# A change to a kernel

A Trainium2 kernel in raw Bass. Each change is traced through the code before it is run; then its result is given, and at the end why.

## The inputs

From the reference program:

~~~python
kernel_name = 'mk_vit_tower_d1_tok_img768_r4_cad461'
~~~

The reference program's inputs, by name, type and shape:

~~~text
x: float32 [64, 3, 96, 96]
L0_tok_ln1_g: float32 [768]
L0_tok_ln1_b: float32 [768]
L0_tok_W_lin: float32 [768, 192]
L0_tok_b_lin: float32 [192]
L0_tok_ln2_g: float32 [192]
L0_tok_ln2_b: float32 [192]
L0_tok_pos_embedding: float32 [1, 37, 192]
L0_tok_cls_token: float32 [1, 1, 192]
L0_attn_Wq: float32 [192, 512]
L0_attn_Wk: float32 [192, 512]
L0_attn_Wv: float32 [192, 768]
L0_attn_Wrk: float32 [32, 512]
L0_attn_r_w_bias: float32 [8, 64]
L0_attn_r_r_bias: float32 [8, 64]
L0_attn_Wo: float32 [768, 192]
L0_attn_bo: float32 [192]
L0_ffn_Wg: float32 [192, 8]
L0_ffn_W1: float32 [8, 192, 768]
L0_ffn_b1: float32 [8, 768]
L0_ffn_W2: float32 [8, 768, 192]
L0_ffn_b2: float32 [8, 192]
~~~

## The kernel

This version passes the check below. Parts that the changes do not touch are left out, as marked.

~~~python
from contextlib import ExitStack
import numpy as np
import concourse.bass as bass
from concourse import mybir
F32 = mybir.dt.float32
BF16 = mybir.dt.bfloat16
FP16 = mybir.dt.float16
F32R = mybir.dt.float32r
I32 = mybir.dt.int32
ALU = mybir.AluOpType
ACT = mybir.ActivationFunctionType
AX = mybir.AxisListType
B, C, IMG, PATCH = 64, 3, 96, 16
NH = IMG // PATCH
D = 192
T = NH * NH + 1
H, K, V, F = 8, 64, 96, 32
R = 2 * T - 1
E, HID = 8, 4 * D
CAP = int(1.25 * B * T * 2 / E)
EPS = 1e-5
IPG = 3
G = IPG * T
NG = -(-B // IPG)
STEPS = NG // 2
ROWS = NG * G
LAST = B * T - (NG - 1) * G
G2 = 2 * G
KD = D // 2
HB = H // 2
WIDE = 640
SKEW = WIDE - 1
REL_IMG = T * SKEW
SPLIT = 96
PD = C * PATCH * PATCH
PC = PD // 128
XF = NH * PD
TAIL = 4
XW = D + TAIL
NT = -(-CAP // 128)
HALF = CAP // 2
HC = HID // 128
FIRST_HALVES = ((0, 384), (384, CAP))
NQKV = 2 * H * K + H * V
HIGH_BY_DVE = (1, 3)
N_EARLY, N_CONST, N_QKV, N_AW = 5, 16, 12, 13
CHUNKS = NH
HALF_B = B // 2
QKV_PIECES = ((0, 512), (512, 1024), (1024, 1408), (1408, 1792))
GROUPS_A = 10
UNITS = NH * NH // 2
NF = NH // 2
# ... lines 53 to 59 stand in the diff
REPEATS_ACT = ((12, 16), (16, 20))
TILE_BANKS = (4, 5, 6, 2, 7, 0)
FAR = 1024.0
FOLD = 1221
BIG = 1.0e6
def level_step(n):
    return float(WAYS ** (LEVELS - 1 - n)) * 2.0 ** -24
assert NG % 2 == 0 and 36 * WIDE + H * R <= REL_IMG
BLOCKS = ((0, 0), (0, 1), (0, 2), (1, 0), (1, 1))
def head_at(j):
    return j % HB * 2 + j // HB
def is_step(s, n):
    return isinstance(s, int) and s == n
def tile_rows(i):
    return min(128, CAP - 128 * i)
def build(nc, x, ln1_g, ln1_b, W_lin, b_lin, ln2_g, ln2_b, pos_embedding, cls_token,
          Wq, Wk, Wv, Wrk, r_w_bias, r_r_bias, Wo, bo, Wg, W1, b1, W2, b2,
          c_ident, c_block, c_ind, c_pos, c_iota, c_upper, c_real, c_tok, c_blank, out):
    h_dram = nc.dram_tensor("h_tokens", [ROWS, D], F32).ap()
    rel_dram = nc.dram_tensor("rel_scores", [NG * IPG * REL_IMG + WIDE], F32).ap()
    xr_dram = nc.dram_tensor("routed_rows", [ROWS, XW], F32).ap()
    sums = nc.dram_tensor("running_sums", [B * T + NT * 128, D], F32).ap()
    with ExitStack() as ctx:
        def sb(name, shape, dt=F32):
            return ctx.enter_context(nc.sbuf_tensor(name, shape, dt))
        phase = ctx.enter_context(ExitStack())
        def early(name, shape, dt=F32):
            return phase.enter_context(nc.sbuf_tensor(name, shape, dt))
        def sem(name):
            return ctx.enter_context(nc.semaphore(name))
        PS = ctx.enter_context(nc.psum_tensor("PS", [128, 8, 512], F32))
        ident = sb("ident", [128, 128])
        eidx = sb("eidx", [128, E])
        h_all = sb("h_all", [G, NG + 2, D])
        b1s = sb("b1s", [128, 2, HC])
        b2e = sb("b2e", [128, 2, D])
        first = sb("first", [128, 2, NT])
        wsel = sb("wsel", [128, 2, NT])
        wtmp = sb("wtmp", [128, 2, NT])
        gid = sb("gid", [128, E, NT], I32)
        valid = sb("valid", [128, E, NT])
        wh = early("wh", [128, 3, NQKV], F32R)
        wl = early("wl", [128, 2, NQKV], F32R)
        wide = early("wide", [128, (NH // 2) * XF])
        block = early("block", [G, G])
        ind = early("ind", [G, IPG])
        pos_f = early("pos_f", [F, R])
        iota8 = early("iota8", [G, 2, E])
        upper = early("upper", [G, G])
        real = early("real", [G, NG])
        tok = early("tok", [G, NG])
        ones = early("ones", [128, 128])
        zeros = early("zeros", [128, D])
        meanw = early("meanw", [128, 128])
        g1 = early("g1", [128, PC])
        bb1 = early("bb1", [128, PC])
        blin = early("blin", [1, D])
        cB = early("cB", [128, D])
        g2B = early("g2B", [128, D])
        b2B = early("b2B", [128, D])
        xT = early("xT", [128, 3, G2], F32R)
        wrk = early("wrk", [F, H * K])
        rk = early("rk", [128, HB, R])
        rwb = early("rwb", [128, HB])
        rrb = early("rrb", [128, HB])
        wo = early("wo", [128, HC, D])
        boB = early("boB", [G, D])
        wg = early("wg", [KD, 2, E])
        def carve(memory):
            at = [0]
            def piece(parts, n, dt=F32):
                words = n if dt is F32 else n // 2
                a, at[0] = at[0], at[0] + words
                assert at[0] <= memory.shape[1]
                v = memory[0:parts, a:a + words]
                return v if dt is F32 else v.bitcast(dt)
            return piece
        xv = wide[:, :].rearrange("p (j w f) -> p j w f", j=NH // 2, w=NH)
        piece = carve(wide)
        wraw = piece(128, 3 * NQKV).rearrange("p (b n) -> p b n", b=3)
        piece = carve(wide)
# ... lines 141 to 150 left out
        piece = carve(wide)
# ... lines 152 to 155 left out
        piece = carve(wide)
# ... lines 157 to 161 left out
        pos = piece(G, NG * E).rearrange("p (a b) -> p a b", a=NG)
        ohp = piece(G, 2 * NG * E).rearrange("p (a b c) -> p a b c", a=2, b=NG)
        posk = piece(G, 2 * NG)
        above = piece(G, 2 * NG * (NT + 1)).rearrange("p (a b) -> p a b", a=2 * NG)
        ohq = piece(G, 2 * NG * NT).rearrange("p (a b) -> p a b", a=2 * NG)
        ohv = piece(G, 2 * NG * NT, FP16).rearrange("p (n j) -> p n j", n=NT)
        tiles = piece(G, 2 * NG)
        inrow = piece(G, 2 * NG, FP16)
        tfold = piece(128, E * NT)
        tneg = piece(128, E * NT)
        bn1 = early("bn1", [128, NH // 2, NH, 2, 6])
        mv1 = early("mv1", [128, NH // 2, NH, 2])
        ve1 = early("ve1", [128, NH // 2, NH])
        rs1 = early("rs1", [128, NH // 2, NH])
        bnt = early("bnt", [128, NH // 2, NH, 6])
        mvt = early("mvt", [128, NH // 2, NH, 2])
        vet = early("vet", [128, NH // 2, NH])
        rst = early("rst", [128, NH // 2, NH])
        nhalf = early("nhalf", [128, NH])
        xr_all = early("xr_all", [G, NG, XW])
        xn = early("xn", [G, 2, D])
        xn2 = early("xn2", [G, 2, D])
        xnT = early("xnT", [KD, 2, G2])
        st = early("st", [G, 6])
        mv = early("mv", [G, 2, 2])
        ve = early("ve", [G, 2])
        rs = early("rs", [G, 2])
        st2 = early("st2", [G, 6])
        mv2 = early("mv2", [G, 2, 2])
        ve2 = early("ve2", [G, 2])
        rs2 = early("rs2", [G, 2])
        mx = early("mx", [G, 2, H])
        rsum = early("rsum", [G, 2, H])
        rinv = early("rinv", [G, 2, H])
        logit = early("logit", [G, NG, E])
        m1 = early("m1", [G, NG])
        m2 = early("m2", [G, NG])
        i1 = early("i1", [G, NG])
        i2 = early("i2", [G, NG])
        oh = early("oh", [G, 2, NG, E])
        ohb = early("ohb", [G, NG, E])
        tmp8 = early("tmp8", [G, NG, E])
        l2 = early("l2", [G, NG, E])
        ex = early("ex", [G, NG])
        w01 = early("w01", [G, 2, NG])
        prio = early("prio", [G, NG])
        part_id = early("part_id", [128, 1], I32)
        part_bits = early("part_bits", [128, 2], I32)
        part_of = early("part_of", [128, 2])
        group_of = early("group_of", [128, E, WAYS])
        same_group = early("same_group", [128, E * WAYS])
        sums_to = early("sums_to", [128, LEVELS, 128], BF16)
        try_at = early("try_at", [128, LEVELS])
        thr = early("thr", [128, LEVELS])
        cnt = early("cnt", [128, LEVELS])
        cnt_bar = early("cnt_bar", [128, LEVELS])
        sgn_sum = early("sgn_sum", [128, LEVELS])
        enough = early("enough", [128, LEVELS], BF16)
        last_in = early("last_in", [128, 1])
        bars = early("bars", [G, NT + 1])
        tokc = early("tokc", [G, NG])
        tokp = early("tokp", [G, NG])
        slot_no = early("slot_no", [128, E, NT])
        upperb = early("upperb", [G, G], BF16)
        onesb = early("onesb", [G, G], BF16)
        narrow_stage = ExitStack()
        phase.enter_context(narrow_stage)
        narrow = narrow_stage.enter_context(nc.sbuf_tensor("narrow", [128, 60 * D], F32))
        piece = carve(narrow)
        W_raw = piece(128, PC * D).rearrange("p (c d) -> p c d", c=PC)
        W_cen = piece(128, PC * D).rearrange("p (c d) -> p c d", c=PC)
        posB = piece(128, NH * NF * D // 2).rearrange("p (c n) -> p c n", c=NH // 2)
        xTt = piece(128, 2 * 6 * 128).rearrange("p (a c n) -> p a c n", a=2, c=6)
        zt = piece(128, UNITS * D).rearrange("p (j w d) -> p j w d", j=NH // 2, w=NH)
        wsum = piece(128, D)
        wb1 = piece(128, D)
        clsB = piece(64, 2 * D).rearrange("p (a d) -> p a d", a=2)
        clsP = piece(64, D)
        piece = carve(narrow)
# ... lines 241 to 248 stand in the diff
        dest = piece(G, 2 * NG * E * NT, FP16).rearrange("p (e n j) -> p e n j", e=E, n=NT)
        narrow_stage.close()
        woh = early("woh", [128, HC, D], F32R)
        wol = early("wol", [128, HC, D], F32R)
        oTh = early("oTh", [128, 2, HC * G], F32R)
        oTl = early("oTl", [128, 2, HC * G], F32R)
        phase.close()
        w1r = sb("w1r", [128, 3, HID])
        w2r = sb("w2r", [128, HC, D])
        xe = sb("xe", [128, 2, NT, XW])
        w1h = sb("w1h", [128, 3, HID], F32R)
        w1l = sb("w1l", [128, 2, HID], F32R)
        w2hl = sb("w2hl", [128, HC, 2, D], F32R)
        b2w = sb("b2w", [128, NT, D])
        acc = sb("acc", [128, NT, D])
        xeT = sb("xeT", [128, 3, CAP], F32R)
        hTh = sb("hTh", [128, HC, CAP], F32R)
        hTl = sb("hTl", [128, HC, CAP], F32R)
        hf = sb("hf", [128, 2, CAP])
        ye = sb("ye", [128, 2, NT, D])
        s_const = sem("const_loaded")
        s_early = sem("tok_weights_loaded")
        s_x = [[sem(f"x_loaded{j}_{f}") for f in range(2)] for j in range(NH // 2)]
        s_aw = sem("attn_weights_loaded")
        s_set = sem("memsets_done")
        s_setv = sem("dve_consts_done")
        s_gw = sem("gw_done")
        s_mean = sem("colmean_psum")
        s_rkp = sem("rk_psum")
        s_wc = sem("w_centred")
        s_rk = sem("rk_ready")
        s_xrc = [sem(f"routed_rows_copied{g}") for g in range(2)]
        s_cls = sem("cls_ready")
        s_tT = sem("tok_transposed")
        s_tTa = sem("tok_evac_act")
        s_tz = sem("tok_product")
        s_tze = sem("tok_product_used")
        s_v1 = sem("tok_var1")
        s_r1 = sem("tok_rstd1")
        s_v2 = sem("tok_var2")
        s_r2 = sem("tok_rstd2")
        s_tn = sem("tok_normed")
        s_pos = sem("positions_ready")
        s_hb = sem("h_with_bias")
        s_wsel = sem("routing_weights_ready")
        s_ht = sem("tok_rows_ready")
        s_ht_last = sem("last_tok_rows_ready")
        s_brow = sem("bias_row_psum")
        s_cb = sem("bias_row_copied")
        s_ho = [sem(f"tok_rows_stored{j}") for j in range(2)]
        s_wo = sem("output_weights_loaded")
        s_h = sem("h_loaded")
        s_va = sem("ln1_var")
        s_ra = sem("ln1_rstd")
        s_xn = sem("ln1_rows")
        s_xTp = sem("xT_psum")
        s_xTh = sem("xT_high")
        s_xT = sem("xT_ready")
        s_qkv = sem("qkv_weights_loaded")
        s_wh = sem("qkv_weights_high")
        s_wl = sem("qkv_weights_low")
        s_qp = sem("q_psum")
        s_kp = sem("k_psum")
        s_qr = sem("q_for_relative_ready")
        s_q = sem("q_ready")
        s_k = sem("k_ready")
        s_rp = [sem(f"rel_psum{g}") for g in range(2)]
        s_re = [sem(f"rel_evacuated{g}") for g in range(2)]
        s_ro = [sem(f"rel_stored{g}") for g in range(2)]
        s_ri = [sem(f"rel_skewed{g}") for g in range(2)]
        s_vp = [sem(f"v_psum{g}") for g in range(2)]
        s_v = [sem(f"v_ready{g}") for g in range(2)]
        s_sp = [sem(f"scores_psum{g}") for g in range(2)]
        s_sc = [sem(f"scores_compact{g}") for g in range(2)]
        s_sh = [sem(f"scores_shifted{g}") for g in range(2)]
        s_p = [sem(f"probs_ready{g}") for g in range(2)]
        s_ptp = [sem(f"pT_psum{g}") for g in range(2)]
        s_pt = [sem(f"pT_ready{g}") for g in range(2)]
        s_op = [sem(f"o_psum{g}") for g in range(2)]
        s_o = [sem(f"o_ready{g}") for g in range(2)]
        s_otp = [sem(f"oT_psum{g}") for g in range(2)]
        s_oth = [sem(f"oT_high{g}") for g in range(2)]
        s_woh = sem("wo_high")
        s_wol = sem("wo_low")
        s_ot = [sem(f"oT_ready{g}") for g in range(2)]
        s_wop = [sem(f"proj_psum{g}") for g in range(2)]
        s_h1 = [sem(f"h1_ready{g}") for g in range(2)]
        s_vb = [sem(f"ln2_var{g}") for g in range(2)]
        s_rb = [sem(f"ln2_rstd{g}") for g in range(2)]
        s_xr = [sem(f"ln2_rows{g}") for g in range(2)]
        s_xrp = sem("xnT_psum")
        s_xrT = sem("xnT_ready")
        s_lp = sem("logits_psum")
        s_l = sem("logits_ready")
        s_d = sem("gap_ready")
        s_e = sem("gap_exp")
        s_iota = sem("iotas_ready")
        s_ktab = sem("search_tables_ready")
        s_mp = sem("member_prios_ready")
        s_mpr = sem("member_prios_repeated")
        s_tail = sem("row_tails_ready")
        s_mpt = sem("member_prios_psum")
        s_sgn = sem("signs_summed")
        s_enough = sem("enough_ready")
        s_dig = sem("digit_psum")
        s_thr = sem("threshold_ready")
        s_ab = sem("kept_classes_ready")
        s_pre = sem("kept_before_psum")
        s_ohe = sem("choices_by_expert_ready")
        s_hot = sem("slot_one_hots_ready")
        s_tab = sem("slot_table_psum")
        s_gid = sem("slot_table_ready")
        s_xs = sem("routed_rows_stored")
        s_b2w = sem("output_bias_weighted")
        s_xe0 = sem("expert_rows_cleared")
        s_one = [sem(f"tile_gathered{n}") for n in range(NT)]
        s_ex = [sem(f"expert_rows_loaded{p}") for p in range(2)]
        s_eb = [sem(f"expert_biases_loaded{p}") for p in range(2)]
        s_w1r = sem("w1_loaded")
        s_w2r = sem("w2_loaded")
        s_w1h = sem("w1_high")
        s_w1l = sem("w1_low")
        s_w2h = sem("w2_high")
        s_w2l = sem("w2_low")
        s_xep = sem("xeT_psum")
        s_xeh = sem("xeT_high")
        s_xel = sem("xeT_low")
        s_hp = sem("hidden_psum")
        s_hg = sem("hidden_ready")
        s_hl = sem("hidden_low_ready")
        s_yp = sem("y_psum")
        s_ye = sem("y_scaled")
        s_zw = sem("w1_low_zeros")
        s_acc0 = sem("sums_cleared")
        s_ys = sem("y_scattered")
        s_h2 = sem("rows_with_attention_stored")
        s_out = sem("out_started")
        def bc(ap, shape):
            return ap.to_broadcast(shape)
        def heads(bank, n):
            return PS[0:G, bank:bank + 2, :].rearrange("p a (h t) -> p (a h) t", h=HB)[:, :, 0:n]
        def hidden_bank(c):
            return 2 + 2 * (c % 3)
        def both_banks(bank):
            return PS[:, bank:bank + 2, :].rearrange("p a n -> p (a n)")[:, 0:CAP]
        blk = ctx.enter_context(nc.Block())
        @blk.sync
        def _(sp):
            def patches(q):
                for u in range(2):
                    for h in range(2):
                        yield 32 * (2 * u + h), 2 * (q % (CHUNKS // 2)) + u, NF * h
            def load_x(q):
                images = slice(q // (CHUNKS // 2) * HALF_B, (q // (CHUNKS // 2) + 1) * HALF_B)
                for p0, n, w in patches(q):
                    sp.dma_start(wide[p0:p0 + HALF_B, q * (XF // 2):(q + 1) * (XF // 2)],
                                 x[n][images, w * PD:(w + NF) * PD]).then_inc(s_x[q // 2][q % 2], 16)
            sp.dma_start(W_raw[:, :, :], W_lin.rearrange("(c p) d -> p c d", p=128)).then_inc(s_early, 16)
            sp.dma_start(g1[:, :], ln1_g).then_inc(s_early, 16)
            sp.dma_start(bb1[:, :], ln1_b).then_inc(s_early, 16)
            row = lambda ap: ap.rearrange("(a d) -> a d", a=1)
            sp.dma_start(blin[:, :], row(b_lin)).then_inc(s_early, 16)
            sp.dma_start(ident[:, :], c_ident).then_inc(s_early, 16)
            load_x(0)
            load_x(1)
            load_x(2)
            sp.dma_start(g2B[:, :], bc(row(ln2_g), [128, D])).then_inc(s_const, 16)
            sp.dma_start(b2B[:, :], bc(row(ln2_b), [128, D])).then_inc(s_const, 16)
            for q in range(CHUNKS // 2):
                for p0, n, w in patches(q):
                    src = pos_embedding[0, 1 + n * NH + w:1 + n * NH + w + NF, :].rearrange("(a t) d -> a (t d)", a=1)
                    sp.dma_start(posB[p0:p0 + HALF_B, q, :], bc(src, [HALF_B, NF * D])).then_inc(s_const, 16)
            sp.dma_start(clsB[:, 0, :], bc(cls_token[0], [64, D])).then_inc(s_const, 16)
            sp.dma_start(clsB[:, 1, :], bc(pos_embedding[0, 0:1, :], [64, D])).then_inc(s_const, 16)
            sp.dma_start(block[:, :], c_block).then_inc(s_aw, 16)
            sp.dma_start(ind[:, :], c_ind).then_inc(s_aw, 16)
            sp.dma_start(pos_f[:, :], c_pos).then_inc(s_aw, 16)
            sp.dma_start(iota8[:, :, :], c_iota[0:G]).then_inc(s_aw, 16)
            sp.dma_start(eidx[:, :], c_iota[:, 0, :]).then_inc(s_aw, 16)
            sp.dma_start(upper[:, :], c_upper).then_inc(s_aw, 16)
            sp.dma_start(real[:, :], c_real).then_inc(s_aw, 16)
            sp.dma_start(wrk[:, :], Wrk).then_inc(s_aw, 16)
            sp.dma_start(rwb[:, :], r_w_bias).then_inc(s_aw, 16)
            sp.dma_start(rrb[:, :], r_r_bias).then_inc(s_aw, 16)
# ... lines 433 to 560 left out
        def _(pe):
# ... lines 562 to 810 left out
            def member_prios(a, z):
                for g in range(a, z):
                    pe.transpose(PS[:, TILE_BANKS[g // 4], (g % 4) * G:(g % 4 + 1) * G],
                                 mpb[:, g, :, :].rearrange("p e k -> p (e k)"), ident[0:G, 0:G]).then_inc(s_mpt, 1)
# ... lines 815 to 937 left out
        def _(act):
            def qkv_high(n):
                act.wait_ge(s_qkv, 16 * N_QKV)
                a, z = QKV_PIECES[n]
                nc.scalar.copy(wh[:, :, a:z], wraw[:, :, a:z]).then_inc(s_wh, 1)
            for u in range(UNITS):
# ... lines 944 to 946 left out
                nc.scalar.copy(xTt[:, u % 2, :, :].rearrange("p (a c) n -> p a (c n)", a=2),
# ... lines 948 to 951 left out
            def rows_transposed(s):
                act.wait_ge(s_xTp, s + 1)
                nc.scalar.copy(xT[:, 0:2, :].rearrange("p k n -> p (k n)"), PS[:, 2, 0:2 * G2]).then_inc(s_xTh, 1)
            def queries(s, q, bias, done):
                for m in range(HB):
                    if m % 2 == 0:
                        act.wait_ge(s_qp, s * 2 + m // 2 + 1)
                    last = nc.scalar.activation(q[:, m, :], PS[:, 1 - m // 2, (m % 2) * G2:(m % 2 + 1) * G2],
                                                ACT.Identity, bias=bias[:, m:m + 1], scale=K ** -0.5)
                last.then_inc(done, 1)
            def relative(s, g):
                act.wait_ge(s_rp[g], s + 1)
                if not is_step(s, 0):
                    act.wait_ge(s_ro[g], 96 * s)
                nc.scalar.copy(rel[:, g, :].rearrange("p (a n) -> p a n", a=2),
                               PS[0:G, (6, 0)[g]:(8, 2)[g], 0:HB * R]).then_inc(s_re[g], 1)
            def outputs(s, g):
                act.wait_ge(s_otp[g], s + 1)
                nc.scalar.copy(oTh[:, g, :].rearrange("p (a n) -> p a n", a=2),
                               PS[:, (6, 4)[g]:(8, 6)[g], 0:3 * G]).then_inc(s_oth[g], 1)
            def values(s, g):
                act.wait_ge(s_vp[g], s + 1)
                nc.scalar.copy(v_sb[:, g, :].rearrange("p (a n) -> p a n", a=2),
                               PS[0:G, 2 * g:2 * g + 2, 0:HB * V]).then_inc(s_v[g], 1)
            def probs(s, g):
                act.wait_ge(s_sh[g], s + 1)
                nc.scalar.activation(
                    pb[:, g, :].rearrange("p (h i t) -> p h i t", h=H, i=IPG),
                    bc(sc[:, g, :].rearrange("p (h a t) -> p h a t", h=H, a=1), [G, H, IPG, T]),
                    ACT.Exp).then_inc(s_p[g], 1)
            def gate_rows(s):
                act.wait_ge(s_xrp, s + 1)
                nc.scalar.copy(xnT[:, :, :].rearrange("p k n -> p (k n)"), PS[0:KD, 3, 0:2 * G2]).then_inc(s_xrT, 1)
            def logits(s):
                act.wait_ge(s_lp, s + 1)
                nc.scalar.copy(logit[:, bass.ds(2 * s, 2), :],
                               PS[0:G, 3, 0:2 * E].rearrange("p (g e) -> p g e", g=2)).then_inc(s_l, 1)
            def gap_exp(b_, at):
                act.wait_ge(s_d, b_ + 1)
                nc.scalar.activation(ex[:, at], ex[:, at], ACT.Exp).then_inc(s_e, 1)
            def last_step():
                s = STEPS - 1
                logits(s - 1)
                probs(s, 0)
                act.wait_ge(s_sh[1], s + 1)
                nc.scalar.activation(pb[0:T, 1, :].rearrange("p (h i t) -> p h i t", h=H, i=IPG)[:, :, 0, :],
                                     sc[0:T, 1, :].rearrange("p (h t) -> p h t", h=H), ACT.Exp).then_inc(s_p[1], 1)
                outputs(s, 0)
                act.wait_ge(s_otp[1], s + 1)
                nc.scalar.copy(oTh[:, 1, :].rearrange("p (a c n) -> p a c n", a=2, c=3)[:, :, :, 0:T],
                               PS[:, 4:6, 0:3 * G].rearrange("p a (c n) -> p a c n", c=3)[:, :, :, 0:T]
                               ).then_inc(s_oth[1], 1)
                gap_exp(0, slice(0, EARLY))
                gate_rows(s)
                logits(s)
                act.wait_ge(s_mp, 1)
                for a, z in REPEATS_ACT:
                    nc.scalar.copy(mpb[:, a:z], bc(mp[:, a:z, :].rearrange("p g (e a) -> p g e a", a=1),
                                                   [G, z - a, E, WAYS])).then_inc(s_mpr, 1)
                gap_exp(1, slice(EARLY, NG))
            rows_transposed(0)
            qkv_high(2)
            qkv_high(3)
            act.wait_ge(s_aw, 16 * N_AW)
            def step(s):
                before_ = not is_step(s, 0)
                if before_:
                    probs(s - 1, 0)
                if before_ and not is_step(s, 1):
                    logits(s - 2)
                queries(s, qr, rrb, s_qr)
                queries(s, qw, rwb, s_q)
                if before_:
                    probs(s - 1, 1)
                relative(s, 0)
                relative(s, 1)
                for g in range(2):
                    if before_:
                        outputs(s - 1, g)
                    values(s, g)
                rows_transposed(s + 1)
                if before_:
                    gate_rows(s - 1)
            step(0)
            act.wait_ge(s_wo, 16)
            nc.scalar.copy(woh[:, :, :], wo[:, :, :]).then_inc(s_woh, 1)
            step(1)
# ... lines 1039 to 1044 stand in the diff
                last = nc.scalar.copy(mp_act[:, (t - BY_DVE) * G:(t - BY_DVE + n) * G], PS[:, bank, 0:n * G])
            last.then_inc(s_mpr, 1)
            act.wait_ge(s_mpr, 3)
            for n in range(LEVELS):
                if n == 0:
# ... lines 1050 to 1056 stand in the diff
                    nc.scalar.copy(ohe[:, :, :, :], oh[:, :, :, :].rearrange("p k g e -> p e k g")).then_inc(s_ohe, 1)
            def w1_high(e):
                act.wait_ge(s_w1r, e * 64 + 64)
                if not is_step(e, 0):
                    act.wait_ge(s_hp, e * HC + HC)
                nc.scalar.copy(w1h[:, :, :], w1r[:, :, :]).then_inc(s_w1h, 1)
            def rows_high(e):
                act.wait_ge(s_xep, e + 2)
                for k in (1, 0):
                    nc.scalar.copy(xeT[:, k, :], both_banks(2 * k)).then_inc(s_xeh, 1)
            def w2_high(e, first):
                act.wait_ge(s_w2r, e * 16 + 16)
                if not first:
                    act.wait_ge(s_yp, e * NT)
                nc.scalar.copy(w2hl[:, :, 0, :], w2r[:, :, :]).then_inc(s_w2h, 1)
            def expert(e, p, i2):
                w2_high(e, False)
                act.wait_ge(s_eb[p], i2 * 32 + 32)
                for c in range(HC):
                    act.wait_ge(s_hp, e * HC + HC + c + 1)
                    src = PS[:, hidden_bank(c):hidden_bank(c) + 2, 0:HALF]
                    act.wait_ge(s_hl, e * HC + HC + c - 1)
                    last = nc.scalar.activation(hf[:, c % 2, :].rearrange("p (a n) -> p a n", a=2), src, ACT.Gelu,
                                                bias=b1s[:, p, c:c + 1])
                    if c not in HIGH_BY_DVE:
                        last = nc.scalar.activation(hTh[:, c, :].rearrange("p (a n) -> p a n", a=2), src, ACT.Gelu,
                                                    bias=b1s[:, p, c:c + 1])
                    last.then_inc(s_hg, 1)
                    if c == 1:
                        act.wait_ge(s_wsel, e + 1)
                        for n in range(NT):
                            last = nc.scalar.activation(b2w[:, n, :], b2e[:, p, :], ACT.Copy,
                                                        scale=wsel[:, p, n:n + 1])
                        last.then_inc(s_b2w, 1)
            def first_rows_high(half):
                a, z = FIRST_HALVES[half]
                act.wait_ge(s_xep, half + 1)
                for k in (1, 0):
                    nc.scalar.copy(xeT[:, k, a:z], PS[:, 2 * k + half, 0:z - a]).then_inc(s_xeh, 1)
            def first_expert():
                act.wait_ge(s_eb[0], 32)
                nc.scalar.activation(hf[:, 0, 0:1], b1s[:, 0, 0:1], ACT.Gelu)
                first_rows_high(0)
                for half, (a, z) in enumerate(FIRST_HALVES):
                    for c in range(HC):
                        act.wait_ge(s_hp, half * HC + c + 1)
                        src = PS[:, hidden_bank(c) + half, 0:z - a]
                        if c >= 2:
                            act.wait_ge(s_hl, half * HC + c - 1)
                        last = nc.scalar.activation(hf[:, c % 2, a:z], src, ACT.Gelu, bias=b1s[:, 0, c:c + 1])
                        if c not in HIGH_BY_DVE:
                            last = nc.scalar.activation(hTh[:, c, a:z], src, ACT.Gelu, bias=b1s[:, 0, c:c + 1])
                        last.then_inc(s_hg, 1)
                        if half == 0 and c == 3:
                            first_rows_high(1)
                        if half == 1 and c == 1:
                            act.wait_ge(s_wsel, 1)
                            for n in range(NT):
                                last = nc.scalar.activation(b2w[:, n, :], b2e[:, 0, :], ACT.Copy,
                                                            scale=wsel[:, 0, n:n + 1])
                            last.then_inc(s_b2w, 1)
            w1_high(0)
            w2_high(0, True)
            first_expert()
            rows_high(1)
            w1_high(1)
            with act.Fori(0, E // 2 - 1) as i:
                for p in (1, 0):
                    e = i * 2 + 2 - p
                    expert(e, p, i + 1 - p)
                    rows_high(e + 1)
                    w1_high(e + 1)
            expert(E - 1, 1, E // 2 - 1)
        @blk.vector
        def _(dve):
            v = nc.vector
            def ch(ins):
                dve.drain()
            v.memset(ones[:, :], 1.0)
# ... lines 1136 to 1155 left out
            v.tensor_copy(thr[:, 0:1], try_at[:, 0:1]).then_inc(s_ktab, 1)
# ... lines 1157 to 1357 left out
                outputs_low(s, 0)
                dve.wait_ge(s_oth[1], s + 1)
                part = lambda t: t[:, 1, :].rearrange("p (a c n) -> p a c n", a=2, c=3)[:, :, :, 0:T]
                v.tensor_tensor(part(oTl), PS[:, 4:6, 0:3 * G].rearrange("p a (c n) -> p a c n", c=3)[:, :, :, 0:T],
                                part(oTh).bitcast(F32), ALU.subtract).then_inc(s_ot[1], 1)
                choice_weights(0, before)
                residual(s)
                member_prios(before)
                dve.wait_ge(s_mp, 1)
                for a, z in REPEATS_DVE:
                    repeat_prios(a, z)
                dve.wait_ge(s_l, STEPS)
                first_choice(after)
                second_logit(after)
                choice_weights(1, after)
                member_prios(after)
                dve.wait_ge(s_mp, 4)
                repeat_prios(EARLY, NG)
            def qkv_low(n):
                dve.wait_ge(s_wh, n + 1)
                a, z = QKV_PIECES[n]
                v.tensor_tensor(wl[:, 0, a:z], wraw[:, 0, a:z], wh[:, 0, a:z].bitcast(F32), ALU.subtract)
                v.tensor_tensor(wl[64:128, 1, a:z], wraw[64:128, 2, a:z], wh[64:128, 2, a:z].bitcast(F32),
                                ALU.subtract).then_inc(s_wl, 1)
            for u in range(UNITS):
                j, w = u // NH, u % NH
                q = u // NF
                if u % NF == 0:
                    dve.wait_ge(s_r1, q + 1)
                dve.wait_ge(s_tz, u + 1)
                v.scalar_tensor_tensor(zt[:, j, w, :], PS[:, 4 + u % 4, 0:D], rs1[:, j, w:w + 1], cB[:, :],
                                       ALU.mult, ALU.add).then_inc(s_tze, 1)
                if q + 1 < CHUNKS:
                    if u % NF == 0:
                        ln1_stats(u + 3)
                        ln1_stats(u + 4)
                    if u % NF == 1:
                        ln1_stats(u + 4)
                        ln1_end(q + 1)
                if u % NF == 1 and q > 0:
                    ln2_rows((q - 1) // 2, (q - 1) % 2)
                if u % NF == 2 and u < UNITS - 1:
                    ln2_stats(q // 2, q % 2)
                if u == UNITS - 3:
                    dve.wait_ge(s_h, 32)
                    ln1_var(0)
                if u == UNITS - 2:
                    ln1_rows(0)
                    qkv_low(0)
            qkv_low(1)
            rows_low(0)
            dve.wait_ge(s_rkp, 1)
            v.tensor_copy(rk[:, :, :].rearrange("p m r -> p (m r)"), PS[:, 6, 0:HB * R]).then_inc(s_rk, 1)
            ln2_stats(NH // 2 - 1, 1)
            qkv_low(2)
            qkv_low(3)
            ln2_rows(NH // 2 - 1, 1)
            dve.wait_ge(s_pos, NH // 2)
            dve.wait_ge(s_tn, NH)
            z3 = zt[:, NH // 2 - 1, NF:]
            three = lambda b_: bc(b_[:, :].rearrange("p (a d) -> p a d", a=1), [128, NF, D])
            ch(v.tensor_tensor(z3, z3, three(g2B), ALU.mult))
            v.tensor_tensor(z3, z3, posB[:, NH // 2 - 1, :].rearrange("p (w d) -> p w d", w=NF),
                            ALU.add).then_inc(s_ht_last, 1)
            dve.wait_ge(s_aw, 16 * N_AW)
            dve.wait_ge(s_h, 64)
            step(0)
            dve.wait_ge(s_woh, 1)
            v.tensor_tensor(wol[:, :, :], wo[:, :, :], woh[:, :, :].bitcast(F32), ALU.subtract).then_inc(s_wol, 1)
            v.tensor_copy(upperb[:, :], upper[:, :])
            ch(v.tensor_scalar(tokp[:, :], tok[:, :], float(FOLD), None, ALU.is_ge))
            ch(v.scalar_tensor_tensor(tokc[:, :], tok[:, :], 2.0, tokp[:, :], ALU.mult, ALU.mult))
            ch(v.scalar_tensor_tensor(tokc[:, :], tokp[:, :], FOLD - 2.0, tokc[:, :], ALU.mult, ALU.subtract))
            ch(v.tensor_tensor(tokc[:, :], tokc[:, :], tok[:, :], ALU.add))
            ch(v.scalar_tensor_tensor(tokc[:, :], tokc[:, :], 1.0, real[:, :], ALU.add, ALU.mult))
            step(1)
            dve.wait_ge(s_h, 96)
            with dve.Fori(2, STEPS) as s:
                step(s)
# ... lines 1437 to 1449 stand in the diff
                dve.wait_ge(s_sgn, n + 1)
                v.tensor_tensor(enough[:, n:n + 1], sgn_sum[:, n:n + 1], cnt_bar[:, n:n + 1], ALU.is_le
                                ).then_inc(s_enough, 1)
            dve.wait_ge(s_ktab, 1)
            for n in range(LEVELS):
                search(n)
            dve.wait_ge(s_dig, LEVELS)
            v.tensor_scalar(last_in[:, :], PS[:, 3, 0:1], LEAST, None, ALU.add).then_inc(s_thr, 1)
            dve.wait_ge(s_dig, LEVELS + 1)
            t3 = bc(PS[0:G, 3:4, 128:256].rearrange("p a (e k) -> p a e k", k=WAYS)[:, :, :, 0], [G, NG, E])
            v.tensor_tensor(ab[:, :, 0, :], mp[:, :, :], t3, ALU.is_gt)
            v.tensor_tensor(ab[:, :, 1, :], mp[:, :, :], t3, ALU.is_equal).then_inc(s_ab, 1)
            dve.wait_ge(s_pre, 1)
            pre = PS[0:G, 7, 0:(NG + 1) * 2 * E].rearrange("p (g c e) -> p g c e", g=NG + 1, c=2)
            v.tensor_scalar(na[:, :], pre[:, NG, 0, :], -FAR, None, ALU.add)
            ch(v.scalar_tensor_tensor(posx[:, :, :], pre[:, 0:NG, 0, :], -FAR, ab[:, :, 0, :], ALU.add, ALU.mult))
            ch(v.tensor_tensor(posy[:, :, :], pre[:, 0:NG, 1, :],
                               bc(na[:, :].rearrange("p (a e) -> p a e", a=1), [G, NG, E]), ALU.add))
            ch(v.tensor_tensor(posy[:, :, :], posy[:, :, :], ab[:, :, 1, :], ALU.mult))
            ch(v.tensor_tensor(pos[:, :, :], posx[:, :, :], posy[:, :, :], ALU.add))
            ch(v.tensor_tensor(ohp[:, :, :, :], oh[:, :, :, :],
                               bc(pos[:, :, :].rearrange("p (a g) e -> p a g e", a=1), [G, 2, NG, E]), ALU.mult))
            ch(v.tensor_reduce(posk[:, :], ohp[:, :, :, :].rearrange("p k g e -> p (k g) e"), AX.X, ALU.add))
            ch(v.tensor_tensor(above[:, :, :], bc(posk[:, :].rearrange("p (j a) -> p j a", a=1), [G, 2 * NG, NT + 1]),
                               bc(bars[:, :].rearrange("p (a n) -> p a n", a=1), [G, 2 * NG, NT + 1]), ALU.is_ge))
            v.tensor_tensor(ohq[:, :, :], above[:, :, 0:NT], above[:, :, 1:NT + 1], ALU.subtract)
            ch(v.tensor_reduce(tiles[:, :], above[:, :, 1:NT], AX.X, ALU.add))
            v.scalar_tensor_tensor(inrow[:, :], tiles[:, :], -128.0, posk[:, :], ALU.mult, ALU.add)
            ch(v.tensor_tensor(ohv[:, :, :].rearrange("p n (k g) -> p k g n", k=2),
                               ohq[:, :, :].rearrange("p (k g) n -> p k g n", k=2),
                               bc(tokc[:, :].rearrange("p (a g b) -> p a g b", a=1, b=1), [G, 2, NG, NT]), ALU.mult))
            dve.wait_ge(s_ohe, 1)
            v.tensor_tensor(dest[:, :, :, :],
                            bc(ohe[:, :, :, :].rearrange("p e (a k) g -> p e a (k g)", a=1), [G, E, NT, 2 * NG]),
                            bc(ohv[:, :, :].rearrange("p (a n) j -> p a n j", a=1), [G, E, NT, 2 * NG]), ALU.mult
                            ).then_inc(s_hot, 1)
            dve.wait_ge(s_iota, 2)
            for k in range(2):
                at = slice(k * NG, (k + 1) * NG)
                v.tensor_tensor(onehot[:, :, at], row_no[:, :, at],
                                bc(inrow[:, at].rearrange("p (a j) -> p a j", a=1), [G, 128, NG]), ALU.is_equal
                                ).then_inc(s_hot, 1)
            dve.wait_ge(s_tab, 1)
            tab = PS[:, 0, 0:E * NT]
            ch(v.tensor_scalar(tneg[:, :], tab, -1.0, 0.0, ALU.mult, ALU.max))
            v.tensor_scalar(tfold[:, :], tab, 0.0, float(FOLD), ALU.is_lt, ALU.mult)
            v.scalar_tensor_tensor(tvoid[:, :], tab, 0.0, slot_no[:, :, :].rearrange("p e n -> p (e n)"),
                                   ALU.is_equal, ALU.mult)
            v.tensor_scalar(valid[:, :, :].rearrange("p e n -> p (e n)"), tab, 0.0, None, ALU.not_equal)
            ch(v.scalar_tensor_tensor(tid[:, :], tneg[:, :], 2.0, tab, ALU.mult, ALU.add))
            ch(v.scalar_tensor_tensor(tvoid[:, :], tfold[:, :], -1.0, tvoid[:, :], ALU.add, ALU.add))
            v.tensor_tensor(gid[:, :, :].rearrange("p e n -> p (e n)"), tid[:, :], tvoid[:, :], ALU.add
                            ).then_inc(s_gid, 1)
            def w1_low(e):
                dve.wait_ge(s_w1h, e + 1)
                v.tensor_tensor(w1l[:, 0, :], w1r[:, 0, :], w1h[:, 0, :].bitcast(F32), ALU.subtract)
                v.tensor_tensor(w1l[64:128, 1, :], w1r[64:128, 2, :], w1h[64:128, 2, :].bitcast(F32),
                                ALU.subtract).then_inc(s_w1l, 1)
            def rows_low(e, p):
                dve.wait_ge(s_xeh, e * 2 + 3)
                ch(v.tensor_tensor(xeT[:, 2, :], both_banks(2), xeT[:, 1, :].bitcast(F32), ALU.subtract))
                dve.wait_ge(s_xeh, e * 2 + 4)
                v.tensor_tensor(xeT[0:64, 1, :], both_banks(0)[0:64], xeT[0:64, 0, :].bitcast(F32),
                                ALU.subtract).then_inc(s_xel, 1)
            def routing(e, p, i):
                t = lambda n: xe[:, p, :, D + n]
                ch(v.tensor_scalar(first[:, p, :], t(2), eidx[:, bass.ds(e, 1)], None, ALU.is_equal))
                ch(v.tensor_tensor(wtmp[:, p, :], first[:, p, :], t(0), ALU.mult))
                ch(v.tensor_scalar(first[:, p, :], first[:, p, :], -1.0, 1.0, ALU.mult, ALU.add))
                ch(v.tensor_tensor(wsel[:, p, :], first[:, p, :], t(1), ALU.mult))
                ch(v.tensor_tensor(wsel[:, p, :], wsel[:, p, :], wtmp[:, p, :], ALU.add))
                v.tensor_tensor(wsel[:, p, :], wsel[:, p, :],
                                valid[:, bass.ds(e, 1), :].rearrange("p a n -> p (a n)"), ALU.mult).then_inc(s_wsel, 1)
            def hidden_low(e, p):
                dve.wait_ge(s_w2h, e + 1)
                v.tensor_tensor(w2hl[:, :, 1, :], w2r[:, :, :], w2hl[:, :, 0, :].bitcast(F32), ALU.subtract
                                ).then_inc(s_w2l, 1)
                for c in range(HC):
                    dve.wait_ge(s_hg, e * HC + HC + c + 1)
# ... lines 1529 to 1593 left out
        def _(pool):
# ... lines 1595 to 1626 left out
            def bias(s):
# ... lines 1628 to 1662 left out
            bias(0)
            ln1(1)
            bias(1)
            with pool.Fori(1, STEPS) as s:
                ln1(s + 1)
                bias(s + 1)
# ... lines 1669 to 1773 left out
~~~

## The check

Each version is built for the chip and then run in the instruction-level simulator with its race detector on. The run must end, and the outputs must be finite and agree with the reference within bounds. A version can fail by a data race, a semaphore race, a deadlock, NaN or inf, wrong values, a read of memory that it has not written, or a refusal by the build. The simulator fills memory that was never written with NaN and refuses most reads of bytes that still belong to an earlier tile.

## Change 1, to the kernel above

~~~diff
--- before.py
+++ after.py
@@ -53,7 +53,7 @@
 WAYS, LEVELS = 16, 6
 LEAST = -0.25 - 2.0 ** -24
 HALF_ULP = 2.0 ** -25
-BY_DVE = 12
+BY_DVE = 9
 BY_ACT = NG - BY_DVE
 EARLY = NG - 2
 REPEATS_DVE = ((0, 6), (6, 12))
@@ -241,8 +241,8 @@
         onehot = piece(G, 2 * NG * 128, FP16).rearrange("p (n j) -> p n j", n=128)
         row_no = piece(G, 2 * NG * 128, FP16).rearrange("p (n j) -> p n j", n=128)
         ohe = piece(G, 2 * NG * E, FP16).rearrange("p (e k g) -> p e k g", e=E, k=2)
-        junk_v = piece(128, BY_DVE * G, BF16)
-        junk_a = piece(128, BY_ACT * G, BF16)
+        junk_v = piece(128, BY_DVE * G + 1, BF16)
+        junk_a = piece(128, BY_ACT * G + 1, BF16)
         mp_act = piece(128, BY_ACT * G)
         tid = piece(128, E * NT)
         tvoid = piece(128, E * NT)
@@ -1039,6 +1039,9 @@
             with act.Fori(2, STEPS) as s:
                 step(s)
             last_step()
+            act.wait_ge(s_mpt, 12)
+            nc.scalar.copy(mp_act[:, 0:3 * G].rearrange("p (a n) -> p a n", a=3),
+                           PS[:, TILE_BANKS[0]:TILE_BANKS[0] + 3, 3 * G:4 * G])
             for n, bank in ((4, TILE_BANKS[3]), (4, TILE_BANKS[4]), (2, TILE_BANKS[5])):
                 t = 4 * TILE_BANKS.index(bank)
                 act.wait_ge(s_mpt, t + n)
@@ -1050,7 +1053,7 @@
                     act.wait_ge(s_ktab, 1)
                 else:
                     act.wait_ge(s_thr, n)
-                nc.scalar.activation(junk_a[:, :], mp_act[:, :], ACT.Sign, bias=thr[:, n:n + 1], scale=-1.0,
+                nc.scalar.activation(junk_a[:, 0:BY_ACT * G], mp_act[:, :], ACT.Sign, bias=thr[:, n:n + 1], scale=-1.0,
                                      accum_out=sgn_sum[:, n:n + 1]).then_inc(s_sgn, 1)
                 if n == 0:
                     act.wait_ge(s_mp, 4)
@@ -1437,13 +1440,13 @@
             last_step()
             def search(n):
                 if n == 0:
-                    dve.wait_ge(s_mpt, BY_DVE)
+                    dve.wait_ge(s_mpt, 12)
                 else:
                     dve.wait_ge(s_dig, n)
                     v.tensor_tensor(thr[:, n:n + 1], PS[:, 3, 0:1], try_at[:, n:n + 1], ALU.add).then_inc(s_thr, 1)
                     dve.wait_ge(s_thr, n)
-                ch(v.tensor_scalar(junk_v[:, :].rearrange("p (a n) -> p a n", a=BY_DVE // 4),
-                                   PS[:, TILE_BANKS[0]:TILE_BANKS[0] + BY_DVE // 4, 0:4 * G], thr[:, n:n + 1], None, ALU.is_gt, ALU.add,
+                ch(v.tensor_scalar(junk_v[:, 0:BY_DVE * G].rearrange("p (a n) -> p a n", a=3),
+                                   PS[:, TILE_BANKS[0]:TILE_BANKS[0] + 3, 0:3 * G], thr[:, n:n + 1], None, ALU.is_gt, ALU.add,
                                    accum_out=cnt[:, n:n + 1]))
                 ch(v.tensor_scalar(cnt_bar[:, n:n + 1], cnt[:, n:n + 1], 2.0, float(BY_ACT * G - 2 * CAP),
                                    ALU.mult, ALU.add))
~~~

### Trace

1. Inventory of the hunks.
   - Constants: `BY_DVE` 12 to 9. `BY_ACT = NG - BY_DVE` then goes from 10 to 13.
   - Carve of `narrow`: `junk_v` and `junk_a` take one extra BF16 element. `mp_act` grows through `BY_ACT`, and `tid`, `tvoid`, `dest` shift.
   - ScalarE: a new wait `s_mpt` >= 12 and a copy from PSUM banks 4, 5, 6, columns 3G:4G, into `mp_act[:, 0:3*G]`.
   - ScalarE search: the output becomes `junk_a[:, 0:BY_ACT * G]`.
   - VectorE search: the wait is the literal 12, the read covers banks 4..6, columns 0:3G, and the output is `junk_v[:, 0:BY_DVE * G]`. `cnt_bar` follows `BY_ACT`.

2. Numbers. T = 37, G = 111, B = 64, so NG = 22 and STEPS = 11. CAP = int(1.25·64·37·2/8) = 740 and NT = 6. EARLY = 20. BY_DVE·G = 999 and BY_ACT·G = 1443, both odd. `piece` takes `n // 2` words for 2-byte types. With +1, `junk_v` is 1000 elements in 500 words and `junk_a` is 1444 elements in 722 words. The slices 0:999 and 0:1443 lie inside, and 999 splits into 3 × 333 for `a=3`.

3. Does the second carve still fit in 60·192 = 11520 words? The nine pieces are all printed:
   - `onehot` 2816, `row_no` 2816, `ohe` 176: 5808.
   - `junk_v` 500: 6308. `junk_a` 722: 7030. `mp_act` 1443: 8473.
   - `tid` 48, `tvoid` 48: 8569. `dest` 2112 FP16 elements = 1056 words: 9625.

   9625 is 1895 words below the assert. Each bitcast starts on a 4-byte word.

4. Do the moved pieces meet a live owner?
   - After `narrow_stage.close()`, `woh`, `wol`, `oTh`, `oTl` take 1152 + 1152 + 1332 + 1332 = 4968 words. If they start where `narrow` starts, they end below 5808, where the first resized piece begins.
   - The first carve puts `zt` at 5568..9024, `wsum` at 9024, `wb1` at 9216, `clsB` at 9408..9792 and `clsP` after it. `mp_act`, now 7030..8473, lies over `zt`, as the former 7029..8139 did.
   - `dest`, now 8569..9625, reaches `clsB` for the first time. `clsB` belongs to the class rows of the token stage. The steps consume `h` through `s_h`, and `dest` is written after every step and the search. The readers of `clsB` stand in left-out lines. The stage order, class rows to stored rows to loaded rows, puts them far earlier.
   - The late buffers: `w1r` to `ye` total about 29140 words, while `wh`, `wl`, `wide` and the small pieces with `xr_all` pass 31900 before `narrow` begins. They do not reach it.

5. Is every group counted once? PE writes group g to `TILE_BANKS[g // 4]`, columns (g%4)·G.
   - Banks 4, 5, 6 hold groups 0-3, 4-7, 8-11.
   - VectorE reads columns 0:333 of each: groups 0,1,2, 4,5,6, 8,9,10. That is 9.
   - The new ScalarE copy reads columns 333:444: groups 3, 7, 11, into `mp_act` 0:333.
   - The loop gives t = 12 to 3G..7G, t = 16 to 7G..11G, and t = 20, n = 2, to 11G..13G.

   Thirteen groups fill 1443 columns with no hole, so Sign reads no unwritten word. Columns up to 444 stay within the 512 of a bank.

6. Does the threshold test still balance? With c members above the threshold in VectorE's part and a in ScalarE's part, Sign(thr − x) sums to 1443 − 2a, ties apart. `cnt_bar` is 2c + 1443 − 1480. `sgn_sum <= cnt_bar` becomes 1443 − 2a <= 2c − 37, so a + c >= 740 = CAP. The constant `float(BY_ACT * G - 2 * CAP)` follows the split. For n = 0, a middle level and n = 5 only `thr[:, n:n+1]` differs. A tie contributes zero on the ScalarE side as before. Which groups sit on which side could matter only for exact ties, and the thresholds carry `LEAST = -0.25 - 2.0 ** -24` in the final form. Their table is left out, but the same comparison already served both sides.

7. Are the rows present when read? `member_prios` increments `s_mpt` once per transpose, and matmuls complete in program order. Value 12 means groups 0..11 have landed if PE goes in ascending order. The old VectorE wait was also 12, and the following ScalarE waits are 16, 20, 22. Keeping `BY_DVE` in the VectorE wait would have given 9, too early for groups 9 and 10. The literal 12 closes that.

8. Does the new copy finish before Sign reads `mp_act`? It has no increment of its own. The third ordinary copy carries `last.then_inc(s_mpr, 1)`, and `act.wait_ge(s_mpr, 3)` follows. `last_step` supplies two increments through `REPEATS_ACT`, this is the third. The ScalarE queue is strict FIFO, and the t = 12 and t = 16 copies rest on the same last increment. The new copy stands in front of them.

9. Can PE overwrite banks 4..6 under the new copy? Any PE work after the search depends on `s_enough`. That depends on `dve.wait_ge(s_sgn, n + 1)`, hence on Sign, hence on the `s_mpr` wait. The release is transitive. The PE lines are left out, but level 0 cannot close without this chain.

10. Do ScalarE and VectorE meet in banks 4..6? Both wait only for `s_mpt` 12. VectorE also waits for `s_ktab`, which it raises itself early on. No semaphore orders the ScalarE copy against `search(0)`. Both accesses are reads, over disjoint columns. The Trainium skill's PSUM page says two engines reading one bank × quadrant at once do collide on the chip. This stays open as a hardware fault. As a memory race it carries no write: no value depends on the order.

11. Is overlap even likely in time? `gap_exp(1, ...)` releases VectorE, which still has the rest of `choice_weights(1, ...)`, `member_prios(after)` and `repeat_prios(EARLY, NG)`. ScalarE goes straight to the 333-element copy, since groups 0..11 were repeated before `dve.wait_ge(s_l, STEPS)`. The copy probably ends before `search(0)` begins. Levels 1 to 5 are behind `s_sgn`, hence after the copy.

12. Operand legality. The ScalarE copy is FP32 PSUM to FP32 SBUF, 128 × 3 × 111 on both sides, with later dimensions stepping inside a partition. VectorE has one PSUM tensor input with a `[P,1]` scalar, and its output matches at 3 × 333. The accumulators keep FP32 `cnt` and `sgn_sum`.

13. Weighing. Space, coverage, counting and completion all close. The riskiest new access is the ScalarE read of banks 4..6 beside the first VectorE search read. It is two reads of disjoint columns, probably apart in time, and the later levels are closed by `dve.wait_ge(s_sgn, n + 1)`. If the checker treats unordered reads of one bank as a conflict, it fails as a bank conflict, which is the main rival. The forecast is a pass, with that reservation.

Verdict before the run: it passes the check (chance of passing: 60 in 100).

### Result

The version failed with a data race.

~~~text
PsumBankConflict: PSUM bank conflict (core 0): DVE READ(PS) and the earlier Activation READ(PS) both use PSUM bank 4, partitions 0-31, and nothing orders them: the earlier instruction is Activation instruction #238 and engine DVE is only synchronized with Activation instructions through #237.
Prior Instruction I-2561 : ACT TensorCopy wait:S[member_prios_psum]>=12 out=[dt.float32@narrow_set+7030:[[11520, 128], [1, 333]]] in=[dt.float32@PS_set+2381:[[4096, 128], [512, 3], [1, 111]]] 
Current Instruction I-3562 : DVE TensorScalarPtr wait:S[member_prios_psum]>=12 out=[dt.bfloat16@narrow_set+11616:[[23040, 128], [1, 999]], dt.float32@cnt_set:[[6, 128], [1, 1]]] in=[dt.float32@PS_set+2048:[[4096, 128], [512, 3], [1, 333]], dt.float32@thr_set:[[6, 128], [1, 1]]] op0=AluOpType.is_gt reverse0=False op1=AluOpType.add reverse1=False apply_transpose=False is_tensor_scalar_addr=False is_scalar_tensor_tensor=False is_tensor_tensor_scan=False negate_second_output=False 
~~~

## Trying a fix

Step 10 found it: Activation #238, the new copy into `narrow_set+7030`, and DVE's level-0 search both wait only for `member_prios_psum` >= 12 and read bank 4. A repair can put a completion increment on that copy and a DVE wait before `search(0)` reads; later levels follow.

~~~diff
--- before.py
+++ after.py
@@ -349,4 +349,5 @@
         s_tail = sem("row_tails_ready")
         s_mpt = sem("member_prios_psum")
+        s_mpc = sem("member_prios_copied")
         s_sgn = sem("signs_summed")
         s_enough = sem("enough_ready")
@@ -1042,5 +1043,5 @@
             act.wait_ge(s_mpt, 12)
             nc.scalar.copy(mp_act[:, 0:3 * G].rearrange("p (a n) -> p a n", a=3),
-                           PS[:, TILE_BANKS[0]:TILE_BANKS[0] + 3, 3 * G:4 * G])
+                           PS[:, TILE_BANKS[0]:TILE_BANKS[0] + 3, 3 * G:4 * G]).then_inc(s_mpc, 1)
             for n, bank in ((4, TILE_BANKS[3]), (4, TILE_BANKS[4]), (2, TILE_BANKS[5])):
                 t = 4 * TILE_BANKS.index(bank)
@@ -1442,4 +1443,5 @@
                 if n == 0:
                     dve.wait_ge(s_mpt, 12)
+                    dve.wait_ge(s_mpc, 1)
                 else:
                     dve.wait_ge(s_dig, n)
~~~

The wait on `s_mpc` puts the copy's read of banks 4 to 6 before every search read. The copy itself waits only for transposes 0 to 11, and what VectorE must raise for the ScalarE work ahead of it comes before `search(0)`, so no cycle arises. The new semaphore leaves the counts of `s_mpr` alone. The remaining risk is a hidden conflict of the moved `dest` with `clsB`, or an unordered access in left-out lines; the stage order makes both unlikely. Chance of passing: 88 in 100.

The patched version passed the check.

The run confirms that the copy-to-search edge satisfies the check and that no second fault shows; the patched version was not run on a chip. The patch cures the fault. It gives up any overlap of the copy with VectorE's level-0 search, and keeps the 9 to 13 split. `dve.wait_ge(s_mpt, 12)` is now redundant, since the copy already stands behind that count. The forecast's stage order for `clsB` rests on left-out lines.

## Why change 1 failed

The Trainium skill's PSUM page gives the deciding rule: accesses of two engines to one bank and quadrant need an order, reads against reads and disjoint columns included. Before the change the searched banks were divided by engine: VectorE read `TILE_BANKS[0]` to `[2]`, ScalarE `[3]` to `[5]`. The new copy sends ScalarE to `[0]` to `[2]` as well, and nothing orders it against `search(0)`. A chip is exposed too, with error 1004 and mostly wrong data where such reads collide. Whether these two would overlap in time is not run.

The trace in hindsight. Step 10 found the exact pair and then discounted it: "As a memory race it carries no write: no value depends on the order." The result counts an unordered read against a read as a failure, and on a chip colliding reads can return wrong data, so values can depend on the overlap.

Step 11 offered likely timing ("The copy probably ends before `search(0)` begins"). That is no ordering: the copy carries no increment, the first later ScalarE increment that the search waits for, `s_sgn`, is waited for only after the level-0 read, and the two printed waits on `s_mpt` name only their common producer. Step 13 ranked the fault as a mere rival.

Step 8's count of three agrees with the printed increments, but it rests on `repeat_prios`, whose body is left out, not raising `s_mpr`.

To carry over. When a change brings a second engine to a PSUM bank in a quadrant that another engine uses, look for an order, by one semaphore or a chain of them, from the completion of one access to the start of the other. A shared wait on the producer, disjoint columns, or both accesses being reads does not supply that order.
